# A change to a kernel

A Trainium2 kernel in raw Bass. Each change is traced through the code before it is run; then its result is given, and at the end why.

## The inputs

From the reference program:

~~~python
kernel_name = 'mk_gnn_preln_d1_gnn_r64_07be55'
~~~

The reference program's inputs, by name, type and shape:

~~~text
x: float32 [100000, 64]
src: int32 [50000]
dst: int32 [50000]
edge_attr_32: float32 [50000, 32]
L0_gnn_Wq: float32 [64, 128]
L0_gnn_bq: float32 [128]
L0_gnn_Wk: float32 [64, 128]
L0_gnn_bk: float32 [128]
L0_gnn_Wv: float32 [64, 128]
L0_gnn_bv: float32 [128]
L0_gnn_We: float32 [32, 128]
L0_gnn_Wp: float32 [128, 64]
L0_gnn_bp: float32 [64]
L0_gnn_ln1_g: float32 [64]
L0_gnn_ln1_b: float32 [64]
L0_gnn_ln2_g: float32 [64]
L0_gnn_ln2_b: float32 [64]
L0_gnn_W1: float32 [64, 64]
L0_gnn_b1: float32 [64]
L0_gnn_W2: float32 [64, 64]
L0_gnn_b2: float32 [64]
~~~

## The kernel

This version passes the check below. Parts that the changes do not touch are left out, as marked.

~~~python
import concourse.bass as bass
from concourse import mybir
from contextlib import ExitStack
def gnn_layer(nc, x, src, dst, eattr, Wq, bq, Wk, bk, Wv, bv, We, Wp, bp,
              g1, be1, g2, be2, W1, b1, W2, b2, ends, edge_rows, states, out):
    f32 = mybir.dt.float32
    i32 = mybir.dt.int32
    ALU = mybir.AluOpType
    ACT = mybir.ActivationFunctionType
    AX = mybir.AxisListType
    P = 128
    N, C = x.shape
    E, ED = eattr.shape
    H = 2
    HC = H * C
    NT, ET = 32, 8
    B = -(-E // (P * ET))
    EPP = B * ET
    PF = E // EPP
    EL = E - PF * EPP
    FULL_EA = EL // ET
    XT = 2 * ET
    ROWS = P * NT
    NB = -(-N // ROWS)
    LASTP = (N - (NB - 1) * ROWS) // NT
    NCH = NT // 8
    EPS = 1e-5
    FAR = float(2 ** 20)
    NEG = -1e30
    SW = HC + 2 * H
    assert NT == 2 * XT and PF == P - 1 and EL % ET == 0 and B % 2 == 1 and NB % 2 == 1
    assert (N - (NB - 1) * ROWS) % NT == 0
    KS = C + ED + 1
    KD = C + 1
    ctx = ExitStack()
    with ctx:
        def sb(name, shape, dt=f32):
            return ctx.enter_context(nc.sbuf_tensor(name, shape, dt))
        def pb(name, shape):
            return ctx.enter_context(nc.psum_tensor(name, shape, f32))
        def sem(name):
            return ctx.enter_context(nc.semaphore(name))
# ... lines 43 to 53 left out
        wq_s = sb("wq_s", [KD, HC])
        wkv_s = sb("wkv_s", [KS, 2, HC])
# ... lines 56 to 58 left out
        w1bd = sb("w1bd", [P, P])
# ... lines 60 to 81 left out
        DX = [sb(f"DX{i}", [P, NT, C]) for i in range(2)]
        DY = sb("DY", [P, NT, C])
        DO = [sb(f"DO{i}", [P, NT, C]) for i in range(2)]
        XO = [sb(f"XO{i}", [P, NT, C]) for i in range(2)]
        OUTS = sb("OUTS", [P, NCH, 8 * C])
# ... lines 87 to 97 left out
        G = [sb(f"G{i}", [P, XT, C]) for i in range(2)]
        X = [sb(f"X{i}", [P, XT, C]) for i in range(2)]
        XD = [sb(f"XD{i}", [P, ET, C]) for i in range(2)]
        Y = sb("Y", [P, XT, C])
        aug_s = [sb(f"aug_s{i}", [P, ET, KS]) for i in range(2)]
        aug_d = sb("aug_d", [P, ET, KD])
        HB = [sb(f"HB{i}", [P, ET, C]) for i in range(2)]
        OE = [sb(f"OE{i}", [P, ET, C]) for i in range(2)]
        OUTE = sb("OUTE", [P, 8 * C])
        rec = [sb(f"rec{i}", [P, ET, SW]) for i in range(2)]
# ... lines 108 to 114 left out
        OV = 2 * XT
        VN = OV + ET
# ... lines 117 to 119 left out
        srcT = DO[0][0:KS, 0:XT, :].rearrange("p (h t) c -> p h (t c)", h=2)
        dstT = DO[0][0:KD, XT:2 * XT, :].rearrange("p (h t) c -> p h (t c)", h=2)
        q_sb = DO[1][:, 0:XT, :].rearrange("p (h t) c -> p h (t c)", h=2)
        aggT = DO[1][:, XT:2 * XT, :].rearrange("p (h t) c -> p h (t c)", h=2)
        qk = DY[:, 0:XT, :].rearrange("p (t g) c -> p t (g c)", g=2)
        aggn = DY[:, XT:2 * XT, :].rearrange("p (t g) c -> p t (g c)", g=2)
# ... lines 126 to 130 left out
        rden = sb("rden", [P, 2, H, ET])
        z2e = sb("z2e", [P, 8 * C])
        z2eT = sb("z2eT", [P, 512])
# ... lines 134 to 152 left out
        tp = [pb(f"tp{i}", [P, 512]) for i in range(2)]
        k_ps = pb("k_ps", [P, 512])
        q_ps = pb("q_ps", [P, 512])
        v_ps = [pb(f"v_ps{i}", [P, 512]) for i in range(2)]
        hid_ps = pb("hid_ps", [P, 512])
# ... lines 158 to 192 left out
        eattr_in = [sem(f"eattr_in{i}") for i in range(2)]
        x_stats = sem("x_stats")
        x_sums = sem("x_sums")
        x_mean = sem("x_mean")
# ... lines 197 to 199 left out
        relued = sem("relued")
# ... lines 201 to 207 left out
        zsrc_ready = sem("zsrc_ready")
# ... lines 209 to 211 left out
        agg_T = sem("agg_T")
        src_ev, dst_ev = sem("src_ev"), sem("dst_ev")
        agg_ev = sem("agg_ev")
        q_mm, k_mm, v_mm = sem("q_mm"), sem("k_mm"), sem("v_mm")
        q_evac = sem("q_evac")
        qk_ready = sem("qk_ready")
# ... lines 218 to 225 left out
        rden_ready = sem("rden_ready")
        wv_ready = sem("wv_ready")
        chain = sem("chain")
        aggn_ready = sem("aggn_ready")
# ... lines 230 to 238 left out
        ze_ev = sem("ze_ev")
        hide_mm = sem("hide_mm")
# ... lines 241 to 265 left out
        f_out = sem("f_out")
        def wide(ap, n):
            return ap.unsqueeze(2).broadcast_to([ap.shape[0], ap.shape[1], n])
        def rows(ap, n):
            return ap.unsqueeze(1).broadcast_to([ap.shape[0], n, ap.shape[1]])
        def tiles(ap):
            return ap.rearrange("p (t c) -> p t c", c=C)
        def flat(ap):
            return ap.rearrange("p a t -> p (a t)")
        ea_main = eattr[0:PF * EPP, :].rearrange("(p t) c -> p t c", t=EPP)
        ea_last = eattr[PF * EPP:E, :].rearrange("(p t) c -> p t c", p=1)
        ECUT = PF // 16 * 16
        LCUT = LASTP // 16 * 16
        block = ctx.enter_context(nc.Block())
        @block.sync
        def _(sp):
            def load_nodes(d, par, tail=False, first=False):
                if not first:
                    sp.wait_ge(d_xused, d - 1)
                if tail:
                    xb = x[d * ROWS:N, :].rearrange("(p j) c -> p j c", j=NT)
                    sp.dma_start(DX[par][0:LCUT], xb[0:LCUT]).then_inc(d_in[par], 16)
                    sp.dma_start(DX[par][LCUT:LASTP], xb[LCUT:LASTP]).then_inc(d_in[par], 16)
                else:
                    xb = x[bass.ds(d * ROWS, ROWS), :].rearrange("(p j) c -> p j c", j=NT)
                    sp.dma_start(DX[par][0:P // 2], xb[0:P // 2]).then_inc(d_in[par], 16)
                    sp.dma_start(DX[par][P // 2:P], xb[P // 2:P]).then_inc(d_in[par], 16)
            def store_nodes(d, tail=False):
                for c in range(NCH):
                    sp.wait_ge(out_ready[c], d + 1)
                    t = slice(8 * c, 8 * c + 8)
                    if tail:
                        ob = out[d * ROWS:N, :].rearrange("(p j) c -> p j c", j=NT)[:, t]
                        sp.dma_start(ob[0:LCUT], tiles(OUTS[0:LCUT, c, :])).then_inc(stored[c], 16)
                        sp.dma_start(ob[LCUT:LASTP], tiles(OUTS[LCUT:LASTP, c, :]))\
                          .then_inc(stored[c], 16)
                    else:
                        ob = out[bass.ds(d * ROWS, ROWS), :].rearrange("(p j) c -> p j c", j=NT)
                        sp.dma_start(ob[:, t], tiles(OUTS[:, c, :])).then_inc(stored[c], 16)
            def load_edges(b, par, n, full=True, first=False):
                sp.wait_ge(ends_stored[par], 16 * n)
                if not first:
                    sp.wait_ge(relued, b - 1)
                sp.dma_start(X[par][:, :, :], ends[:, bass.ds(b * XT, XT), :])\
                  .then_inc(ends_in[par], 16)
                if not first:
                    sp.wait_ge(src_T, 2 * (b - 1))
                ea = aug_s[par][:, :, C:C + ED]
                sp.dma_start(ea[0:ECUT], ea_main[0:ECUT, bass.ds(b * ET, ET), :])\
                  .then_inc(eattr_in[par], 16)
                sp.dma_start(ea[ECUT:PF], ea_main[ECUT:PF, bass.ds(b * ET, ET), :])\
                  .then_inc(eattr_in[par], 16)
                sp.dma_start(ea[PF:P], ea_last[:, bass.ds(b * ET, ET) if full else slice(0, ET), :])\
                  .then_inc(eattr_in[par], 16)
            def load_targets(b, par, first=False):
                if not first:
                    sp.wait_ge(mlpe_mm, b - 1)
                sp.dma_start(XD[par][:, :, :], ends[:, bass.ds(b * XT + ET, ET), :])\
                  .then_inc(xd_in[par], 16)
            def store_targets(b):
                sp.wait_ge(oute_ready, b + 1)
                sp.dma_start(edge_rows[:, bass.ds(b * ET, ET), :], tiles(OUTE[:, :]))\
                  .then_inc(rows_stored, 16)
            def store_states(s, par):
                sp.wait_ge(chain, ET * (s + 1))
                sp.dma_start(states[:, bass.ds(s * ET, ET), :], rec[par][:, :, :])\
                  .then_inc(state_stored[par], 16)
# ... lines 333 to 383 left out
            store_nodes(NB - 1, tail=True)
            def step(s, par, n, load=True, targets=True, **kw):
                if load:
                    load_edges(s + 2, par, n + 1, **kw)
                load_targets(s, par, first=not targets)
                if targets:
                    store_targets(s - 2)
                store_states(s, par)
            step(0, 0, 1, targets=False)
            step(1, 1, 1, targets=False)
            SPLIT = (FULL_EA - 2) // 2
# ... lines 395 to 422 left out
            def tick(i, first=False):
                if not first:
                    pool.wait_ge(ticked, i)
                pool.tensor_tensor(ticks[:, 0:1], ticks[:, 1:2], ticks[:, 2:3], ALU.add)\
                    .then_inc(ticked, 1)
# ... lines 428 to 440 left out
            def keep_block(b, par, n, i):
                pool.wait_ge(gathered[par], 16 * XT * n)
                tick(i)
                pool.dma_start(ends[:, bass.ds(b * XT, XT), :], G[par][:, :, :])\
                    .then_inc(ends_stored[par], 16)
# ... lines 446 to 463 left out
            def fetch_rows(b, par, n, i, first=False):
                pool.wait_ge(rows_stored, 16 * (b + 1))
                if not first:
                    pool.wait_ge(scattered[par], 16 * ET * (n - 1))
                pool.tensor_copy(idx[par][:, 0:ET], scati[:, bass.ds(b * ET, ET)])\
                    .then_inc(idx_ready, 1)
                pool.wait_ge(idx_ready, B + b + 1)
                tick(i)
                pool.dma_start(G[par][:, 0:ET, :], edge_rows[:, bass.ds(b * ET, ET), :])\
                    .then_inc(rows_in[par], 16)
            def scatter_block(par, n, i):
                pool.wait_ge(rows_in[par], 16 * n)
                tick(i)
                for t in range(ET):
                    pool.indirect_dma_start(
                        out, bass.IndirectOffsetOnAxis(ap=idx[par][:, t:t + 1], axis=0),
                        G[par][:, t, :], None, bounds_check=last_row, oob_is_err=False)\
                        .then_inc(scattered[par], 16)
# ... lines 482 to 509 left out
        def _(pe):
            pe.wait_ge(consts_in, 16 * 21)
            pe.wait_ge(w_placed, 1)
            def fold(outp, m, i, n, edge):
                lc, lb, lo = pick[m]
                def r(t):
                    return flat(t[:, i:i + n, :])
                pe.matmul(outp, lc[:, :], r(gwqkv), start=True, stop=False)
                pe.matmul(outp, lb[:, :], r(wqkv), start=False, stop=False)
                if edge:
                    for a in range(n):
                        pe.matmul(outp[:, a * HC:(a + 1) * HC], place_edge[:, :], we[:, :],
                                  start=False, stop=False)
                pe.matmul(outp, lo[:, :], r(bqkv), start=False, stop=True)
# ... lines 524 to 529 left out
            def transposes(bank, m, srcs, done):
                for j, a in enumerate(srcs):
                    ins = pe.transpose(tp[bank][0:m, j * P:(j + 1) * P], a, ident[:, :])
                ins.then_inc(done, 1)
            def nodes_mlp(d, par, first=False):
                def turn(c):
                    pe.wait_ge(z2_ready[c], d + 1)
                    if c >= 2:
                        pe.wait_ge(z_ev[c - 2], d + 1)
                    elif not first:
                        pe.wait_ge(z_ev[c + 2], d)
                    transposes(c % 2, P, [z2[:, c, j * P:(j + 1) * P] for j in range(4)], z_T[c])
                def up(c):
                    pe.wait_ge(z_ev[c], d + 1)
                    if c >= 2:
                        pe.wait_ge(gelu_done[c - 2], d + 1)
                    pe.matmul(hid_b[c % 2][:, :], w1bd[:, :], z2T[:, c, :], start=True, stop=True)\
                      .then_inc(hid_mm[c], 1)
# ... lines 548 to 564 left out
                for c in range(NCH):
                    turn(c)
                    up(c)
                    if c:
                        down(c - 1)
                down(NCH - 1)
            nodes_mlp(0, 0, first=True)
            with pe.Fori(0, NB // 2) as k:
                nodes_mlp(2 * k + 1, 1)
                nodes_mlp(2 * k + 2, 0)
            for c in range(NCH):
                pe.wait_ge(out_ready[c], NB)
            def qkv(s, par, n, first=False):
                for h in range(2):
                    if h == 0:
                        pe.wait_ge(eattr_in[par], 48 * n)
                        pe.wait_ge(zsrc_ready, s + 1)
                        if not first:
                            pe.wait_ge(agg_ev, 2 * s)
                    else:
                        pe.wait_ge(src_ev, 2 * s + 1)
                    transposes(0, KS, [aug_s[par][:, 4 * h + j, :] for j in range(4)], src_T)
                    if h == 0:
                        pe.wait_ge(zdst_ready, s + 1)
                    else:
                        pe.wait_ge(dst_ev, 2 * s + 1)
                    transposes(1, KD, [aug_d[:, 4 * h + j, :] for j in range(4)], dst_T)
                    pe.wait_ge(src_ev, 2 * s + h + 1)
                    if not first:
                        pe.wait_ge(wv_ready, 2 * (s - 1) + h + 1)
                    for j in range(4):
                        ins = pe.matmul(v_ps[h][:, j * P:(j + 1) * P],
                                        srcT[:, h, j * P:(j + 1) * P],
                                        wkv_s[:, 1, :], start=True, stop=True)
                    ins.then_inc(v_mm, 1)
                    pe.wait_ge(dst_ev, 2 * s + h + 1)
                    if h or not first:
                        pe.wait_ge(q_evac, 2 * s + h)
                    for j in range(4):
                        ins = pe.matmul(q_ps[:, j * P:(j + 1) * P], dstT[:, h, j * P:(j + 1) * P],
                                        wq_s[:, :], start=True, stop=True)
                    ins.then_inc(q_mm, 1)
                    if h or not first:
                        pe.wait_ge(qk_ready, 2 * s + h)
                    for j in range(4):
                        ins = pe.matmul(k_ps[:, j * P:(j + 1) * P], srcT[:, h, j * P:(j + 1) * P],
                                        wkv_s[:, 0, :], start=True, stop=True)
                    ins.then_inc(k_mm, 1)
            def targets_mlp(s, par, n, qkv_done=True):
                if qkv_done:
                    pe.wait_ge(src_ev, 2 * s + 2)
                else:
                    pe.wait_ge(agg_ev, 2 * B)
                    pe.wait_ge(ze_ev, s - 2)
                pe.wait_ge(z2e_ready, s - 1)
                transposes(0, P, [z2e[:, j * P:(j + 1) * P] for j in range(4)], ze_T)
                pe.wait_ge(o_proj, s if qkv_done else B)
                if not qkv_done:
                    pe.wait_ge(oute_ready, s - 2)
                pe.wait_ge(xd_in[par], 16 * n)
                pe.matmul(res_ps[:, :], ones_row[:, :], flat(b2row[:, :, :]),
                          start=True, stop=False)
                pe.matmul(res_ps[:, :], ident[:, :], flat(XD[par][:, :, :]),
                          start=False, stop=False)
                pe.matmul(res_ps[:, :], ident[:, :], flat(OE[par][:, :, :]),
                          start=False, stop=False)
                pe.wait_ge(ze_ev, s - 1)
                pe.matmul(hid_ps[:, :], w1bd[:, :], z2eT[:, :], start=True, stop=True)\
                  .then_inc(hide_mm, 1)
                pe.wait_ge(gelue_done, s - 1)
                for j in range(4):
                    ins = pe.matmul(res_ps[:, j * P:(j + 1) * P], hide[:, j * P:(j + 1) * P],
                                    w2bd[:, :], start=False, stop=j == 3)
                ins.then_inc(mlpe_mm, 1)
            def project(s, mlp_before):
                pe.wait_ge(aggn_ready, s + 1)
                for h, bank in enumerate((1, 0)):
                    if mlp_before and bank == 0:
                        pe.wait_ge(ze_ev, s - 1)
                    transposes(bank, P, [aggn[:, 4 * h + j, :] for j in range(4)], agg_T)
                if mlp_before:
                    pe.wait_ge(oute_ready, s - 1)
                pe.matmul(res_ps[:, :], ones_row[:, :], flat(bprow[:, :, :]),
                          start=True, stop=False)
                for h in range(2):
                    pe.wait_ge(agg_ev, 2 * s + h + 1)
                    for j in range(4):
                        ins = pe.matmul(res_ps[:, (4 * h + j) * C:(4 * h + j + 1) * C],
                                        aggT[:, h, j * P:(j + 1) * P], wp[:, :],
                                        start=False, stop=h == 1 and j == 3)
                ins.then_inc(proj_mm, 1)
# ... lines 656 to 695 left out
        def _(act):
            def nodes_relu(d, par, c, early=False):
                if c % 2 == 0:
                    act.wait_ge(d_centered, 2 * d + c // 2 + 1)
                if c == 0:
                    act.wait_ge(d_rs, d + 1)
                    if not early:
                        act.wait_ge(d_xused, d - 1)
                for t in range(8 * c, 8 * c + 8):
                    ins = act.activation(DO[par][:, t, :], DY[:, t, :], ACT.Relu,
                                         scale=drs[:, t:t + 1])
                ins.then_inc(d_relued, 1)
            def nodes_step(d, par, relu=True, mlp=True, early=False):
                if relu:
                    act.wait_ge(d_xvar, d + 1)
                if mlp:
                    act.wait_ge(d_ovar, d)
                act.activation(dsd[:, :], dvars[:, :], ACT.Sqrt).then_inc(d_sd, 1)
                def turned(c):
                    act.wait_ge(z_T[c], d)
                    act.activation(z2T[:, c, :], tp[c % 2][:, :], ACT.Copy).then_inc(z_ev[c], 1)
                def out_chunk(c):
                    act.wait_ge(mlp_mm[c], d)
                    if not early:
                        act.wait_ge(stored[c], 16 * (d - 1))
                    act.activation(OUTS[:, c, :], res_b[c % 2][:, :], ACT.Copy)\
                       .then_inc(out_ready[c], 1)
                for c in range(NCH):
                    if relu:
                        nodes_relu(d, par, c, early)
                    if mlp and c == NCH // 2 - 1:
                        turned(0)
                if mlp:
                    for c in range(NCH):
                        if c:
                            turned(c)
                        if c >= 2:
                            out_chunk(c - 2)
                        act.wait_ge(hid_mm[c], d)
                        act.activation(hid[:, c, :], hid_b[c % 2][:, :], ACT.Gelu,
                                       bias=b1g[:, 0:1]).then_inc(gelu_done[c], 1)
                    out_chunk(NCH - 2)
                    out_chunk(NCH - 1)
            nodes_step(0, 0, mlp=False, early=True)
            nodes_step(1, 1, early=True)
            nodes_step(2, 0)
            with act.Fori(1, NB // 2) as k:
                nodes_step(2 * k + 1, 1)
                nodes_step(2 * k + 2, 0)
            nodes_step(NB, 1, relu=False)
            def evacuate_qkv(s):
                for h in range(2):
                    act.wait_ge(src_T, 2 * s + h + 1)
                    act.activation(srcT[:, h, :], tp[0][0:KS, :], ACT.Copy).then_inc(src_ev, 1)
                    act.wait_ge(dst_T, 2 * s + h + 1)
                    act.activation(dstT[:, h, :], tp[1][0:KD, :], ACT.Copy).then_inc(dst_ev, 1)
                    act.wait_ge(q_mm, 2 * s + h + 1)
                    act.activation(q_sb[:, h, :], q_ps[:, :], ACT.Copy).then_inc(q_evac, 1)
            def exps(s):
                act.wait_ge(ex_ready, s + 1)
                act.activation(cw[:, :, :, 1:ET + 1].rearrange("p a h t -> p (a h) t"),
                               ex[:, :, :, :].rearrange("p a h t -> p (a h) t"), ACT.Exp)\
                   .then_inc(cw_ready, 1)
            def relus(b, par):
                act.wait_ge(x_mean, b + 1)
                for t in range(XT):
                    ins = act.activation(Y[:, t, :], X[par][:, t, :], ACT.Relu,
                                         bias=nmean[:, t:t + 1])
                ins.then_inc(relued, 1)
            def turned(s):
                act.wait_ge(ze_T, s - 1)
                act.activation(z2eT[:, :], tp[0][:, :], ACT.Copy).then_inc(ze_ev, 1)
            def mlp(s, early=False):
                act.wait_ge(hide_mm, s - 1)
                act.activation(hide[:, :], hid_ps[:, :], ACT.Gelu, bias=b1g[:, 0:1])\
                   .then_inc(gelue_done, 1)
                act.wait_ge(mlpe_mm, s - 1)
                if not early:
                    act.wait_ge(rows_stored, 16 * (s - 2))
                act.activation(OUTE[:, :], res_ps[:, :], ACT.Copy).then_inc(oute_ready, 1)
            def roots(s, norms=True, targets=True):
                if norms:
                    act.wait_ge(y_var, s + 2)
                if targets:
                    act.wait_ge(o_var, s)
                act.activation(sd[:, :], vars_[:, :], ACT.Sqrt).then_inc(sd_ready, 1)
            def project(s):
                for h in range(2):
                    act.wait_ge(agg_T, 2 * s + h + 1)
                    act.activation(aggT[:, h, :], tp[1 - h][:, :], ACT.Copy).then_inc(agg_ev, 1)
            def step(s, par, with_mlp=True, early=False, norms=True, targets=True):
                evacuate_qkv(s)
                if with_mlp:
                    turned(s)
                if norms:
                    relus(s + 1, 1 - par)
                exps(s)
                if with_mlp:
                    mlp(s, early)
                roots(s, norms, targets)
                project(s)
            relus(0, 0)
            roots(-1, targets=False)
            step(0, 0, with_mlp=False, targets=False)
            step(1, 1, with_mlp=False)
            step(2, 0, early=True)
            step(3, 1)
            with act.Fori(2, B // 2) as k:
                step(2 * k, 0)
                step(2 * k + 1, 1)
            step(B - 1, 0, norms=False)
            turned(B)
# ... lines 808 to 817 left out
            act.wait_ge(f_zT, 1)
            act.activation(fzT[:, 0, :], v_ps[0][0:C, 0:P], ACT.Copy).then_inc(f_zev, 1)
            act.wait_ge(f_hid, 1)
            act.activation(fzT[:, 1, :], v_ps[1][0:C, P:2 * P], ACT.Gelu, bias=b1g[0:C, 0:1])\
               .then_inc(f_gelu, 1)
        @block.vector
        def _(dve):
            linked = [0]
            def link(ins):
                linked[0] += 1
                ins.then_inc(link_done, 1)
                dve.wait_ge(link_done, linked[0])
# ... lines 830 to 890 left out
            for h in range(2):
                a, z = h * C, (h + 1) * C
                dve.tensor_copy(w1bd[a:z, a:z], tp[0][a:z, 0:C])
            dve.tensor_tensor(b1g[:, :], b1col[:, :], hid_ps[:, 0:1], ALU.add).then_inc(w_ready, 1)
            def variances(st, w, sums, diff2, n, mean_to=None, mean_done=None, factor=0.5):
                dve.tensor_tensor(w[:, 1, :], st[:, :, 1], st[:, :, 4], ALU.subtract)
# ... lines 897 to 907 left out
            def nodes_statistics(d, par, n):
                dve.wait_ge(d_in[par], 32 * n)
                for t in range(NT):
                    ins = dve.bn_stats(dst_x[:, t, :], DX[par][:, t, :])
                ins.then_inc(d_xstats, 1)
            def nodes_bias(d, par):
                for c in range(NCH):
                    dve.wait_ge(d_relued, NCH * d + c + 1)
                    o = DO[par][:, 8 * c:8 * c + 8, :]
                    ins = dve.tensor_tensor(o, o, rows(bp_b[:, :], 8), ALU.add)
                ins.then_inc(d_biased, 1)
            def nodes_variances(d):
                dve.wait_ge(d_xstats, d + 1)
                variances(dst_x, dsm, d_xsums, d_xdiff2, d + 1, dmean[:, :], d_mean)\
                    .then_inc(d_xv64, 1)
                dve.wait_ge(d_xv64, d + 1)
                dve.tensor_scalar(dvars[:, 0:NT], dsm[:, 3, :], 1.0 / C, EPS, ALU.mult, ALU.add)\
                   .then_inc(d_xvar, 1)
            def nodes_second(d, par, early=False):
                dve.wait_ge(d_biased, d + 1)
                for t in range(NT):
                    ins = dve.bn_stats(dst_o[:, t, :], DO[par][:, t, :])
                ins.then_inc(d_ostats, 1)
                if not early:
                    dve.wait_ge(mlp_mm[NCH - 1], d - 1)
                dve.wait_ge(d_ostats, d + 1)
                variances(dst_o, dsm2, d_osums, d_odiff2, d + 1).then_inc(d_ov64, 1)
# ... lines 935 to 939 left out
            def nodes_center(d, par):
                dve.wait_ge(d_mean, d + 1)
                for a, z in ((0, NT // 2), (NT // 2, NT)):
                    dve.tensor_tensor(DY[:, a:z, :], DX[par][:, a:z, :], wide(dmean[:, a:z], C),
                                      ALU.subtract).then_inc(d_centered, 1)
            def nodes_roots(d):
                dve.wait_ge(d_sd, d + 1)
                dve.reciprocal(drs[:, :], dsd[:, :]).then_inc(d_rs, 1)
                dve.wait_ge(d_rs, d + 1)
            def nodes_z(d, par):
                for c in range(NCH):
                    dve.tensor_tensor(tiles(z2[:, c, :]), DO[par][:, 8 * c:8 * c + 8, :],
                                      wide(drs[:, NT + 8 * c:NT + 8 * c + 8], C), ALU.mult)\
                       .then_inc(z2_ready[c], 1)
            def nodes_step(d, par, n, early=False):
                nodes_statistics(d, par, n)
                nodes_bias(d - 1, 1 - par)
                nodes_variances(d)
                nodes_second(d - 1, 1 - par, early)
                nodes_center(d, par)
                nodes_roots(d)
                nodes_z(d - 1, 1 - par)
# ... lines 962 to 974 left out
            def inverse_roots(s):
                dve.wait_ge(sd_ready, s + 2)
                dve.reciprocal(rs[:, :], sd[:, :]).then_inc(rs_ready, 1)
                dve.wait_ge(rs_ready, s + 2)
            def x_statistics(b, par, a, z):
                for t in range(a, z):
                    ins = dve.bn_stats(xst[:, t, :], X[par][:, t, :])
                if z == XT:
                    ins.then_inc(x_stats, 1)
            def x_variances(b):
                dve.wait_ge(x_stats, b + 1)
                variances(xst, sm, x_sums, x_diff2, b + 1, nmean[:, :], x_mean, -0.5)\
                    .then_inc(x_v64, 1)
            def x_eps(b):
                dve.wait_ge(x_v64, b + 1)
                dve.tensor_scalar(vars_[:, 0:XT], sm[:, 3, :], 1.0 / C, EPS, ALU.mult, ALU.add)\
                   .then_inc(x_var, 1)
            def y_statistics(b, ts):
                for t in ts:
                    ins = dve.bn_stats(yst[:, t, :], Y[:, t, :])
                if ts[-1] == XT - 1:
                    ins.then_inc(y_stats, 1)
            def y_variances(b):
                dve.wait_ge(x_var, b + 1)
                dve.tensor_scalar(sm2[:, 0, :], vars_[:, 0:XT], EPS, None, ALU.mult)
                dve.wait_ge(y_stats, b + 1)
                variances(yst, sm2, y_sums, y_diff2, b + 1).then_inc(y_v64, 1)
                dve.wait_ge(y_v64, b + 1)
                dve.scalar_tensor_tensor(vars_[:, XT:OV], sm2[:, 3, :], 1.0 / C, sm2[:, 0, :],
                                         ALU.mult, ALU.add).then_inc(y_var, 1)
            def scale_rows(b, par):
                dve.tensor_tensor(aug_s[par][:, :, 0:C], Y[:, 0:ET, :],
                                  wide(rs[:, XT:XT + ET], C), ALU.mult).then_inc(zsrc_ready, 1)
                dve.tensor_tensor(aug_d[:, :, 0:C], Y[:, ET:XT, :],
                                  wide(rs[:, XT + ET:OV], C), ALU.mult).then_inc(zdst_ready, 1)
            def residual_rows(b, par):
                dve.tensor_tensor(HB[par][:, :, :], Y[:, ET:XT, :], wide(rs[:, ET:XT], C),
                                  ALU.mult).then_inc(h_ready, 1)
            def o_variances(s):
                dve.wait_ge(o_stats, s + 1)
                variances(ost, sm3, o_sums, o_diff2, s + 1).then_inc(o_v64, 1)
                dve.wait_ge(o_v64, s + 1)
                dve.tensor_scalar(vars_[:, OV:VN], sm3[:, 3, :], 1.0 / C, EPS, ALU.mult, ALU.add)\
                   .then_inc(o_var, 1)
            def z_second(s, par):
                dve.tensor_tensor(tiles(z2e[:, :]), OE[par][:, :, :], wide(rs[:, OV:VN], C),
                                  ALU.mult).then_inc(z2e_ready, 1)
            def products(s, h):
                dve.wait_ge(q_evac, 2 * s + h + 1)
                dve.wait_ge(k_mm, 2 * s + h + 1)
                dve.tensor_tensor(qk[:, 4 * h:4 * h + 4, :].rearrange("p t c -> p (t c)"),
                                  k_ps[:, :], q_sb[:, h, :], ALU.mult).then_inc(qk_ready, 1)
            def scores(s, par):
                dve.tensor_copy(alpha[:, :, 0:1], mx[1 - par][:, :, ET:ET + 1])
                dve.wait_ge(qk_ready, 2 * s + 2)
                dve.tensor_reduce(alpha[:, :, 1:ET + 1].rearrange("p h t -> p t h"),
                                  qk[:, :, :].rearrange("p t (h c) -> p t h c", h=H),
                                  AX.X, ALU.add).then_inc(alpha_ready, 1)
            def maxima(s, par):
                dve.wait_ge(alpha_ready, s + 1)
                dve.tensor_tensor_scan(flat(mx[par][:, :, :]),
                                       keepm[:, bass.ds(s, 1), :, :]
                                       .rearrange("p b h t -> p (b h t)"),
                                       flat(alpha[:, :, :]), NEG, ALU.add, ALU.max)\
                   .then_inc(mx_ready, 1)
            def exponents(s, par):
                m = mx[par]
                dve.wait_ge(mx_ready, s + 1)
                dve.tensor_tensor(ex[:, 0, :, :], m[:, :, 0:ET], m[:, :, 1:ET + 1],
                                  ALU.subtract).then_inc(mx_diff, 1)
                dve.tensor_tensor(ex[:, 1, :, :], alpha[:, :, 1:ET + 1], m[:, :, 1:ET + 1],
                                  ALU.subtract)
                dve.wait_ge(mx_diff, s + 1)
                dve.tensor_tensor(ex[:, 0, :, :], ex[:, 0, :, :],
                                  keepm[:, bass.ds(s, 1), :, 1:ET + 1]
                                  .rearrange("p b h t -> p (b h) t"), ALU.add)\
                   .then_inc(ex_ready, 1)
            def weighted_values(s, par, stores):
                R = rec[par]
                dve.wait_ge(cw_ready, s + 1)
                dve.tensor_copy(cw[:, 1, :, 0:1], den[1 - par][:, :, ET:ET + 1])\
                   .then_inc(den_prev_in, 1)
                if stores is not None:
                    dve.wait_ge(state_stored[par], 16 * stores)
                for h in range(2):
                    dve.wait_ge(v_mm, 2 * s + h + 1)
                    for g in range(H):
                        ins = dve.tensor_tensor(
                            R[:, 4 * h:4 * h + 4, g * C:(g + 1) * C],
                            v_ps[h][:, :].rearrange("p (t c) -> p t c", c=HC)
                            [:, :, g * C:(g + 1) * C],
                            wide(cw[:, 1, g, 1 + 4 * h:5 + 4 * h], C), ALU.mult)
                    ins.then_inc(wv_ready, 1)
                    if h == 0:
                        dve.wait_ge(den_prev_in, s + 1)
                        dve.tensor_tensor_scan(flat(den[par][:, :, :]), flat(cw[:, 0, :, :]),
                                               flat(cw[:, 1, :, :]), 0.0, ALU.mult, ALU.add)\
                           .then_inc(den_ready, 1)
            def sums(s, par, between):
                R = rec[par]
                dve.wait_ge(den_ready, s + 1)
                dve.tensor_scalar(rden[:, 0, :, :], den[par][:, :, 1:ET + 1], 1e-8,
                                  None, ALU.add).then_inc(den_eps, 1)
                dve.tensor_copy(R[:, :, HC:HC + H].rearrange("p t h -> p h t"),
                                mx[par][:, :, 1:ET + 1])
                dve.tensor_copy(R[:, :, HC + H:SW].rearrange("p t h -> p h t"),
                                den[par][:, :, 1:ET + 1])
                dve.wait_ge(den_eps, s + 1)
                dve.reciprocal(rden[:, 1, :, :], rden[:, 0, :, :]).then_inc(rden_ready, 1)
                dve.wait_ge(wv_ready, 2 * s + 2)
                for t in range(ET):
                    prev = rec[1 - par][:, ET - 1, :] if t == 0 else R[:, t - 1, :]
                    if t > 0:
                        dve.wait_ge(chain, ET * s + t)
                    for h in range(H):
                        a, z = h * C, (h + 1) * C
                        ins = dve.scalar_tensor_tensor(R[:, t, a:z], prev[:, a:z],
                                                       cw[:, 0, h, t + 1:t + 2], R[:, t, a:z],
                                                       ALU.mult, ALU.add)
                    ins.then_inc(chain, 1)
                    between(t)
            def averages(s, par):
                dve.wait_ge(chain, ET * (s + 1))
                dve.wait_ge(rden_ready, s + 1)
                for g in range(H):
                    a, z = g * C, (g + 1) * C
                    ins = dve.tensor_tensor(aggn[:, :, a:z], rec[par][:, :, a:z],
                                            wide(rden[:, 1, g, :], C), ALU.mult)
                ins.then_inc(aggn_ready, 1)
            def add_projection(s, par, first):
                if not first:
                    dve.wait_ge(mlpe_mm, s - 1)
                dve.wait_ge(h_ready, s + 1)
                dve.wait_ge(proj_mm, s + 1)
                dve.tensor_tensor(OE[par][:, :, :], tiles(res_ps[:, :]), HB[par][:, :, :],
                                  ALU.add).then_inc(o_proj, 1)
                dve.wait_ge(o_proj, s + 1)
                for t in range(ET):
                    ins = dve.bn_stats(ost[:, t, :], OE[par][:, t, :])
                ins.then_inc(o_stats, 1)
            def step(s, par, n=None, stores=None, early=False, norms=True, targets=True):
                b = s + 1
                if norms:
                    dve.wait_ge(ends_in[1 - par], 16 * n)
                    x_statistics(b, 1 - par, 0, XT)
                    x_variances(b)
                products(s, 0)
                if norms:
                    x_eps(b)
                products(s, 1)
                scores(s, par)
                if targets:
                    o_variances(s - 1)
                maxima(s, par)
                exponents(s, par)
                weighted_values(s, par, stores)
                if norms:
                    dve.wait_ge(relued, b + 1)
                sums(s, par, (lambda t: y_statistics(b, (2 * t, 2 * t + 1))) if norms
                     else lambda t: None)
                if norms:
                    y_variances(b)
                averages(s, par)
                inverse_roots(s)
                if norms:
                    scale_rows(b, 1 - par)
                if targets:
                    z_second(s - 1, 1 - par)
                if norms:
                    residual_rows(b, 1 - par)
                add_projection(s, par, early)
            dve.wait_ge(ends_in[0], 16)
            x_statistics(0, 0, 0, XT)
            x_variances(0)
            x_eps(0)
            dve.wait_ge(relued, 1)
            y_statistics(0, range(XT))
            y_variances(0)
            inverse_roots(-1)
            scale_rows(0, 0)
            residual_rows(0, 0)
            step(0, 0, 1, early=True, targets=False)
            step(1, 1, 2, early=True)
            with dve.Fori(1, B // 2) as k:
                step(2 * k, 0, k + 1, stores=k)
                step(2 * k + 1, 1, k + 2, stores=k)
            step(B - 1, 0, stores=B // 2, norms=False)
            o_variances(B - 1)
            inverse_roots(B)
            z_second(B - 1, 0)
            steps = [0]
            def flink(ins, to=None):
                if to is None:
                    steps[0] += 1
                    ins.then_inc(f_link, 1)
                    dve.wait_ge(f_link, steps[0])
                else:
                    ins.then_inc(to, 1)
# ... lines 1173 to 1237 left out
_W = ["Wq", "bq", "Wk", "bk", "Wv", "bv", "We", "Wp", "bp", "ln1_g", "ln1_b", "ln2_g", "ln2_b",
      "W1", "b1", "W2", "b2"]
_INS = ["x", "src", "dst", "edge_attr_32"] + [f"L0_gnn_{n}" for n in _W]
def kernel(**inputs):
# ... lines 1242 to 1248 left out
    for name in _INS:
        a = _np.ascontiguousarray(inputs[name])
        arrays[f"in_{name}"] = a
        args.append(nc.dram_tensor(f"in_{name}", a.shape, _mybir.dt.from_np(a.dtype),
# ... lines 1253 to 1256 left out
    ends = nc.dram_tensor("ends", (128, 2 * per, c), f32, kind="Internal").ap()
    edge_rows = nc.dram_tensor("edge_rows", (128, per, c), f32, kind="Internal").ap()
    states = nc.dram_tensor("states", (128, per, 2 * c + 4), f32, kind="Internal").ap()
    out = nc.dram_tensor("out_0", (n, c), f32, kind="ExternalOutput").ap()
# ... lines 1261 to 1264 left out
~~~

## The check

Each version is built for the chip and then run in the instruction-level simulator with its race detector on. The run must end, and the outputs must be finite and agree with the reference within bounds. A version can fail by a data race, a semaphore race, a deadlock, NaN or inf, wrong values, a read of memory that it has not written, or a refusal by the build. The simulator fills memory that was never written with NaN and refuses most reads of bytes that still belong to an earlier tile. The race detector takes semaphore waits and drains, with what follows from them, as order. Queue order serves between TensorE's matmuls and transposes, except in the row-tile case below; on another engine it does not order a compute instruction's write after an earlier compute instruction's read, whatever the distance. It also counts as data races, when nothing orders them, two engines on one PSUM bank and 32-partition quadrant, reads included; two matmuls from different row tiles of one tiling mode into one bank and quadrant; and two Pool instructions in which different Q7 cores both read or both write the same 16 partitions, the cores being counted from each operand's start partition. A wait on an engine's compute instruction covers its earlier compute instructions. Most reads of SBUF or PSUM bytes last written under another tensor's name are refused, padding included.

## Change 1, to the kernel above

~~~diff
--- before.py
+++ after.py
@@ -575,21 +575,36 @@
             for c in range(NCH):
                 pe.wait_ge(out_ready[c], NB)
             def qkv(s, par, n, first=False):
+                pe.wait_ge(eattr_in[par], 48 * n)
+                pe.wait_ge(zsrc_ready, s + 1)
+                if not first:
+                    pe.wait_ge(agg_ev, 2 * s)
                 for h in range(2):
-                    if h == 0:
-                        pe.wait_ge(eattr_in[par], 48 * n)
-                        pe.wait_ge(zsrc_ready, s + 1)
-                        if not first:
-                            pe.wait_ge(agg_ev, 2 * s)
-                    else:
+                    if h:
                         pe.wait_ge(src_ev, 2 * s + 1)
                     transposes(0, KS, [aug_s[par][:, 4 * h + j, :] for j in range(4)], src_T)
-                    if h == 0:
+                    if h:
+                        pe.wait_ge(dst_ev, 2 * s + 1)
+                    else:
                         pe.wait_ge(zdst_ready, s + 1)
-                    else:
-                        pe.wait_ge(dst_ev, 2 * s + 1)
                     transposes(1, KD, [aug_d[:, 4 * h + j, :] for j in range(4)], dst_T)
+                def q(h):
+                    pe.wait_ge(dst_ev, 2 * s + h + 1)
+                    if h or not first:
+                        pe.wait_ge(q_evac, 2 * s + h)
+                    for j in range(4):
+                        ins = pe.matmul(q_ps[:, j * P:(j + 1) * P], dstT[:, h, j * P:(j + 1) * P],
+                                        wq_s[:, :], start=True, stop=True)
+                    ins.then_inc(q_mm, 1)
+                def k(h):
                     pe.wait_ge(src_ev, 2 * s + h + 1)
+                    if h or not first:
+                        pe.wait_ge(qk_ready, 2 * s + h)
+                    for j in range(4):
+                        ins = pe.matmul(k_ps[:, j * P:(j + 1) * P], srcT[:, h, j * P:(j + 1) * P],
+                                        wkv_s[:, 0, :], start=True, stop=True)
+                    ins.then_inc(k_mm, 1)
+                def v(h):
                     if not first:
                         pe.wait_ge(wv_ready, 2 * (s - 1) + h + 1)
                     for j in range(4):
@@ -597,19 +612,12 @@
                                         srcT[:, h, j * P:(j + 1) * P],
                                         wkv_s[:, 1, :], start=True, stop=True)
                     ins.then_inc(v_mm, 1)
-                    pe.wait_ge(dst_ev, 2 * s + h + 1)
-                    if h or not first:
-                        pe.wait_ge(q_evac, 2 * s + h)
-                    for j in range(4):
-                        ins = pe.matmul(q_ps[:, j * P:(j + 1) * P], dstT[:, h, j * P:(j + 1) * P],
-                                        wq_s[:, :], start=True, stop=True)
-                    ins.then_inc(q_mm, 1)
-                    if h or not first:
-                        pe.wait_ge(qk_ready, 2 * s + h)
-                    for j in range(4):
-                        ins = pe.matmul(k_ps[:, j * P:(j + 1) * P], srcT[:, h, j * P:(j + 1) * P],
-                                        wkv_s[:, 0, :], start=True, stop=True)
-                    ins.then_inc(k_mm, 1)
+                q(0)
+                k(0)
+                q(1)
+                v(0)
+                k(1)
+                v(1)
             def targets_mlp(s, par, n, qkv_done=True):
                 if qkv_done:
                     pe.wait_ge(src_ev, 2 * s + 2)
@@ -618,6 +626,9 @@
                     pe.wait_ge(ze_ev, s - 2)
                 pe.wait_ge(z2e_ready, s - 1)
                 transposes(0, P, [z2e[:, j * P:(j + 1) * P] for j in range(4)], ze_T)
+                pe.wait_ge(ze_ev, s - 1)
+                pe.matmul(hid_ps[:, :], w1bd[:, :], z2eT[:, :], start=True, stop=True)\
+                  .then_inc(hide_mm, 1)
                 pe.wait_ge(o_proj, s if qkv_done else B)
                 if not qkv_done:
                     pe.wait_ge(oute_ready, s - 2)
@@ -628,17 +639,14 @@
                           start=False, stop=False)
                 pe.matmul(res_ps[:, :], ident[:, :], flat(OE[par][:, :, :]),
                           start=False, stop=False)
-                pe.wait_ge(ze_ev, s - 1)
-                pe.matmul(hid_ps[:, :], w1bd[:, :], z2eT[:, :], start=True, stop=True)\
-                  .then_inc(hide_mm, 1)
                 pe.wait_ge(gelue_done, s - 1)
                 for j in range(4):
                     ins = pe.matmul(res_ps[:, j * P:(j + 1) * P], hide[:, j * P:(j + 1) * P],
                                     w2bd[:, :], start=False, stop=j == 3)
                 ins.then_inc(mlpe_mm, 1)
             def project(s, mlp_before):
-                pe.wait_ge(aggn_ready, s + 1)
                 for h, bank in enumerate((1, 0)):
+                    pe.wait_ge(aggn_ready, 2 * s + h + 1)
                     if mlp_before and bank == 0:
                         pe.wait_ge(ze_ev, s - 1)
                     transposes(bank, P, [aggn[:, 4 * h + j, :] for j in range(4)], agg_T)
@@ -721,19 +729,19 @@
                     act.activation(OUTS[:, c, :], res_b[c % 2][:, :], ACT.Copy)\
                        .then_inc(out_ready[c], 1)
                 for c in range(NCH):
-                    if relu:
-                        nodes_relu(d, par, c, early)
-                    if mlp and c == NCH // 2 - 1:
-                        turned(0)
-                if mlp:
-                    for c in range(NCH):
-                        if c:
-                            turned(c)
+                    if relu and c < NCH // 2:
+                        nodes_relu(d, par, 2 * c, early)
+                    if mlp:
+                        turned(c)
                         if c >= 2:
                             out_chunk(c - 2)
+                    if relu and c < NCH // 2:
+                        nodes_relu(d, par, 2 * c + 1, early)
+                    if mlp:
                         act.wait_ge(hid_mm[c], d)
                         act.activation(hid[:, c, :], hid_b[c % 2][:, :], ACT.Gelu,
                                        bias=b1g[:, 0:1]).then_inc(gelu_done[c], 1)
+                if mlp:
                     out_chunk(NCH - 2)
                     out_chunk(NCH - 1)
             nodes_step(0, 0, mlp=False, early=True)
@@ -749,6 +757,7 @@
                     act.activation(srcT[:, h, :], tp[0][0:KS, :], ACT.Copy).then_inc(src_ev, 1)
                     act.wait_ge(dst_T, 2 * s + h + 1)
                     act.activation(dstT[:, h, :], tp[1][0:KD, :], ACT.Copy).then_inc(dst_ev, 1)
+                for h in range(2):
                     act.wait_ge(q_mm, 2 * s + h + 1)
                     act.activation(q_sb[:, h, :], q_ps[:, :], ACT.Copy).then_inc(q_evac, 1)
             def exps(s):
@@ -756,9 +765,10 @@
                 act.activation(cw[:, :, :, 1:ET + 1].rearrange("p a h t -> p (a h) t"),
                                ex[:, :, :, :].rearrange("p a h t -> p (a h) t"), ACT.Exp)\
                    .then_inc(cw_ready, 1)
-            def relus(b, par):
-                act.wait_ge(x_mean, b + 1)
-                for t in range(XT):
+            def relus(b, par, half):
+                if half == 0:
+                    act.wait_ge(x_mean, b + 1)
+                for t in range(half * ET, (half + 1) * ET):
                     ins = act.activation(Y[:, t, :], X[par][:, t, :], ACT.Relu,
                                          bias=nmean[:, t:t + 1])
                 ins.then_inc(relued, 1)
@@ -779,22 +789,25 @@
                 if targets:
                     act.wait_ge(o_var, s)
                 act.activation(sd[:, :], vars_[:, :], ACT.Sqrt).then_inc(sd_ready, 1)
-            def project(s):
-                for h in range(2):
-                    act.wait_ge(agg_T, 2 * s + h + 1)
-                    act.activation(aggT[:, h, :], tp[1 - h][:, :], ACT.Copy).then_inc(agg_ev, 1)
+            def project(s, h):
+                act.wait_ge(agg_T, 2 * s + h + 1)
+                act.activation(aggT[:, h, :], tp[1 - h][:, :], ACT.Copy).then_inc(agg_ev, 1)
             def step(s, par, with_mlp=True, early=False, norms=True, targets=True):
                 evacuate_qkv(s)
                 if with_mlp:
                     turned(s)
                 if norms:
-                    relus(s + 1, 1 - par)
+                    relus(s + 1, 1 - par, 0)
                 exps(s)
+                if norms:
+                    relus(s + 1, 1 - par, 1)
                 if with_mlp:
                     mlp(s, early)
+                project(s, 0)
                 roots(s, norms, targets)
-                project(s)
-            relus(0, 0)
+                project(s, 1)
+            relus(0, 0, 0)
+            relus(0, 0, 1)
             roots(-1, targets=False)
             step(0, 0, with_mlp=False, targets=False)
             step(1, 1, with_mlp=False)
@@ -991,6 +1004,8 @@
                    .then_inc(x_var, 1)
             def y_statistics(b, ts):
                 for t in ts:
+                    if t % ET == 0:
+                        dve.wait_ge(relued, 2 * b + t // ET + 1)
                     ins = dve.bn_stats(yst[:, t, :], Y[:, t, :])
                 if ts[-1] == XT - 1:
                     ins.then_inc(y_stats, 1)
@@ -1070,6 +1085,17 @@
                         dve.tensor_tensor_scan(flat(den[par][:, :, :]), flat(cw[:, 0, :, :]),
                                                flat(cw[:, 1, :, :]), 0.0, ALU.mult, ALU.add)\
                            .then_inc(den_ready, 1)
+            def averages(s, par, half):
+                R = rec[par]
+                dve.wait_ge(chain, ET * s + 4 * half + 4)
+                if half == 0:
+                    dve.wait_ge(rden_ready, s + 1)
+                t = slice(4 * half, 4 * half + 4)
+                for g in range(H):
+                    a, z = g * C, (g + 1) * C
+                    ins = dve.tensor_tensor(aggn[:, t, a:z], R[:, t, a:z],
+                                            wide(rden[:, 1, g, t], C), ALU.mult)
+                ins.then_inc(aggn_ready, 1)
             def sums(s, par, between):
                 R = rec[par]
                 dve.wait_ge(den_ready, s + 1)
@@ -1093,14 +1119,8 @@
                                                        ALU.mult, ALU.add)
                     ins.then_inc(chain, 1)
                     between(t)
-            def averages(s, par):
-                dve.wait_ge(chain, ET * (s + 1))
-                dve.wait_ge(rden_ready, s + 1)
-                for g in range(H):
-                    a, z = g * C, (g + 1) * C
-                    ins = dve.tensor_tensor(aggn[:, :, a:z], rec[par][:, :, a:z],
-                                            wide(rden[:, 1, g, :], C), ALU.mult)
-                ins.then_inc(aggn_ready, 1)
+                    if t == 3:
+                        averages(s, par, 0)
             def add_projection(s, par, first):
                 if not first:
                     dve.wait_ge(mlpe_mm, s - 1)
@@ -1118,6 +1138,8 @@
                     dve.wait_ge(ends_in[1 - par], 16 * n)
                     x_statistics(b, 1 - par, 0, XT)
                     x_variances(b)
+                if targets:
+                    add_projection(s - 1, 1 - par, early)
                 products(s, 0)
                 if norms:
                     x_eps(b)
@@ -1128,13 +1150,11 @@
                 maxima(s, par)
                 exponents(s, par)
                 weighted_values(s, par, stores)
-                if norms:
-                    dve.wait_ge(relued, b + 1)
                 sums(s, par, (lambda t: y_statistics(b, (2 * t, 2 * t + 1))) if norms
                      else lambda t: None)
                 if norms:
                     y_variances(b)
-                averages(s, par)
+                averages(s, par, 1)
                 inverse_roots(s)
                 if norms:
                     scale_rows(b, 1 - par)
@@ -1142,12 +1162,10 @@
                     z_second(s - 1, 1 - par)
                 if norms:
                     residual_rows(b, 1 - par)
-                add_projection(s, par, early)
             dve.wait_ge(ends_in[0], 16)
             x_statistics(0, 0, 0, XT)
             x_variances(0)
             x_eps(0)
-            dve.wait_ge(relued, 1)
             y_statistics(0, range(XT))
             y_variances(0)
             inverse_roots(-1)
@@ -1155,10 +1173,13 @@
             residual_rows(0, 0)
             step(0, 0, 1, early=True, targets=False)
             step(1, 1, 2, early=True)
-            with dve.Fori(1, B // 2) as k:
+            step(2, 0, 2, stores=1, early=True)
+            step(3, 1, 3, stores=1)
+            with dve.Fori(2, B // 2) as k:
                 step(2 * k, 0, k + 1, stores=k)
                 step(2 * k + 1, 1, k + 2, stores=k)
             step(B - 1, 0, stores=B // 2, norms=False)
+            add_projection(B - 1, 0, False)
             o_variances(B - 1)
             inverse_roots(B)
             z_second(B - 1, 0)
~~~

### Trace

1. Hunks in order.
- PE `qkv`: both transposes first, then q(0), k(0), q(1), v(0), k(1), v(1). Touches tp[0], tp[1], q_ps, k_ps, v_ps and src_ev, dst_ev, q_evac, qk_ready, wv_ready.
- PE `targets_mlp`: the hid_ps matmul moves ahead of the o_proj wait.
- PE `project`: `aggn_ready` now counts two per step.
- ACT `nodes_step`: relu chunks interleave with `turned`, `out_chunk` and Gelu.
- ACT `evacuate_qkv`: q copies follow all transposed copies.
- ACT `relus`: split into halves of 8 tiles, each ending in `.then_inc(relued, 1)`. `project` is split around `roots`, and the prologue calls both halves.
- DVE `y_statistics`: waits relued `2 * b + t // ET + 1`; the old relued waits are removed.
- DVE `averages`: split into halves, half 0 after t == 3 of the chain.
- DVE `add_projection`: moved to the next step. Steps 2 and 3 are peeled, and one call is added after step B-1.

2. `qkv`, step s. Does h=1 overwrite tp[0] or tp[1] before evacuation? `pe.wait_ge(src_ev, 2 * s + 1)` and `pe.wait_ge(dst_ev, 2 * s + 1)` precede it. q(0) waits dst_ev 2s+1 and q_evac 2s; q(1) waits dst_ev 2s+2 and q_evac 2s+1. ACT copies q_ps after both dst copies, which PE enables before q(0), so no cycle forms. k(h) waits src_ev 2s+h+1 and qk_ready 2s+h. v(h) has lost its own src_ev wait, but v(0) follows k(0) and v(1) follows k(1) on PE, and each k waits for that same src_ev. v_ps reuse keeps its wv_ready wait.

3. `targets_mlp`. hid_ps is now written before res_ps. Its last reader is the previous Gelu, covered by the earlier trip's `pe.wait_ge(gelue_done, ...)` on PE. z2eT is covered by `pe.wait_ge(ze_ev, s - 1)`. For z2eT reuse, ACT's later `turned` follows the earlier trip's hide_mm wait. Closed.

4. ACT node phase, NCH = 4. New order: relu0, turned0, relu1, gelu0; relu2, turned1, relu3, gelu1; turned2, out0, gelu2; turned3, out1, gelu3; out2, out3. Can turned(0) block something it depends on? It needs z2 of node block d-1, which DVE makes after `nodes_roots(d)`; that needs d_sd, issued by ACT before any relu. `nodes_bias(d)`, which needs all four relus, belongs to DVE step d+1. PE turn(2) needs z_ev[0] and up(2) needs gelu_done[0], both already issued. `down` is left out, but mlp_mm[0] was already needed before gelu2 in the old order. No cycle appears in printed lines. DY reuse stays ordered by DVE's wait for d_relued 4(d+1).

5. `averages` and `project`. aggn_ready reaches 2s+1 after t=3 and 2s+2 after the second half; PE waits 2s+h+1. Tiles 0..3 feed bank 1 and tiles 4..7 feed bank 0, matching the halves. Does half 0 of step s overwrite aggn while PE still transposes step s-1? DVE step s first runs `add_projection(s - 1, ...)` with `dve.wait_ge(proj_mm, s)`, and proj_mm sits on a later PE matmul. Ordered.
ACT runs project(s, 0), roots, project(s, 1). roots waits y_var s+2, which DVE issues without agg_ev; the second half of averages follows on DVE and needs no ACT work from project(s, 1). No deadlock.

6. `add_projection` moved. Step 1 runs it for 0 (early), step 2 for 1 (early), step 3 for 2 with mlpe_mm >= 1, matching the old waits. HB for s is read in DVE step s+1 ahead of `residual_rows(s+2)`, on the same parity. o_stats for s-1 is issued before `o_variances(s - 1)`. The last call, B-1, precedes `o_variances(B - 1)`. Peeled values: step 2 has n=2, stores=1 and step 3 has n=3, stores=1, equal to k=1 of the old loop.

7. `relued`, consumer by consumer. Producer: block b brings the count from 2b to 2b+2. DVE `y_statistics(b)` waits 2b+1 at t=0 and 2b+2 at t=8: right. The other printed consumer is SP `load_edges`, untouched: `sp.wait_ge(relued, b - 1)` before `sp.dma_start(X[par][:, :, :], ends[...])`. That number was right for one increment per block: b-1 meant block b-2 was done. With two per block, the full count would be 2(b-1). Does another wait cover the gap?

8. Middle trip, SP step s, load_edges(s+2) overwriting X[s % 2] last read by block s. SP has just finished step s-1, whose `store_states` waits `chain` >= 8s. On DVE in step s-1, between(4) calls y_statistics(s, (8, 9)) and waits relued >= 2s+2 before chain steps t=5..7 can issue. So chain 8s implies both relu halves of block s are done. For s >= 1 the stale constant is harmless; the order comes through chain.

9. First trip, s=0: `step(0, 0, 1, targets=False)` calls load_edges(2, 0, 2). No store_states precedes it. Waits before the X[0] DMA: ends_stored[0] >= 32 and relued >= 1. The preceding `store_nodes(NB - 1, tail=True)` waits out_ready, whose increments come from ACT's nodes_step(NB), ahead of relus(0, 0, 0); it says nothing about the relus.
ACT: relus(0, 0, 0) reads X[0] tiles 0..7 and increments relued to 1. relus(0, 0, 1) then reads X[0] tiles 8..15 as `act.activation(Y[:, t, :], X[par][:, t, :], ...)` and raises it to 2. SP is released at 1, so the DMA writes all 16 tiles of X[0] with nothing ordering it against eight ACT reads.

10. Can ends_stored[0] >= 32 supply the order? It comes from Pool's `keep_block`, whose printed waits are gathered and ticked. `gather_block` and SP's preceding lines are left out. No printed Pool wait involves relued, and the SP wait on relued stands there as the guard for the X buffer. The `src_T` wait in load_edges comes after the X DMA, so it cannot help. DVE's reads of X[0] are covered, since x_mean precedes the relus.

11. Y reuse, for completeness: relus(s+1, ..., 0) writes Y after x_mean s+2, which DVE issues after scale_rows and residual_rows for block s. z2e reuse: z_second follows sd_ready s+2, which follows ACT's ze_T wait. Both ordered.

12. Weighing: deadlock paths and PSUM banks close in the printed lines. The split doubles relued's rate while SP's threshold stays at b-1. Chain hides this from step 1 on, but load_edges(2) has no such cover. The expected first failure is a data race on X[0] between the SP DMA for block 2 and ACT's second relu half of block 0. Each wait is met by a determined count, so the forecast is a data race and not a semaphore race.

Verdict before the run: it fails with a data race (chance of passing: 6 in 100).

### Result

The version failed with a data race.

~~~text
RaceCondition: Single-core race (core 0)
WRITE(X0) without proper synchronization with prior op READ(X0) which is Activation instruction #1135, but this WRITE is only synchronized with Activation instructions through #1134. The current op is SDMA packets on HWDGE queue of SP (qSPDynamicHW) engines 0,1,2,3,4,5,6,7,8,9,10,11,12,13,14,15 (#190 on engine 0).
Prior Instruction I-2227 : ACT Activation out=[dt.float32@Y_set+512:[[1024, 128], [1, 64]]] in=[dt.float32@X0_set+512:[[1024, 128], [1, 64]], dt.float32@nmean_set+8:[[16, 128], [1, 1]], 1, 0] func=ActivationFunctionType.Relu 
Current Instruction I-222 :  SP DMACopy wait:S[relued]>=1 out=[dt.float32@X0_set:[[1024, 128], [1, 1024]]] in=[dt.float32@ends_set+2048:[[50176, 128], [1, 1024]]] queue=qSPDynamicHW mode=Copy oob_is_err=True cce_op=AluOpType.bypass single_packet=False ant_dge_precooked=True  update:S[ends_in0]+=16
~~~

## Trying a fix

Step 9 of the trace found this fault: `wait:S[relued]>=1` releases the whole-X0 write of `load_edges(2, 0, 2)`, covering Activation only through #1134. Read #1135, at X0 offset 512, is tile 8, first of the second half. Two increments per block require `2 * (b - 1)`.

~~~diff
--- before.py
+++ after.py
@@ -306,5 +306,5 @@
                 sp.wait_ge(ends_stored[par], 16 * n)
                 if not first:
-                    sp.wait_ge(relued, b - 1)
+                    sp.wait_ge(relued, 2 * (b - 1))
                 sp.dma_start(X[par][:, :, :], ends[:, bass.ds(b * XT, XT), :])\
                   .then_inc(ends_in[par], 16)
~~~

Block b reuses the buffer of block b-2, whose second relu half brings `relued` to 2(b-1); for b = 2 the DMA now waits for 2. Both prologue halves precede anything that needs block 2, and later trips already reach this count through `chain`, so no cycle appears. All increments come from ACT in order, so no semaphore race is expected. Left-out consumers of `aggn_ready` or `relued`, or a second fault behind the first, remain the risk. Chance of passing: 86 in 100.

The patched version passed the check.

The patched version passed, so waiting for both halves of block b-2 removes the race in `load_edges`; it was not run on a chip. The patch cures the fault: it waits for the last read of the buffer and adds no order beyond that. From `load_edges(3, ...)` on, `chain` already implies the count, so only the load of block 2 gives up an overlap, which was the race. The reordered hunks passed together, not one by one.

## Why change 1 failed

The deciding rule, that a wait covers an engine's work only up to the counted increment, shows in the code and the message. Before the change the single increment came after all 16 tiles of a block, so the old threshold covered the whole buffer. A run on a chip could read wrong data: the Trainium skill (Trainium Architecture — The Big Picture) says that engines synchronize only through semaphores and that unsynced concurrent access to the same memory is a real hazard; not run there.

The trace in hindsight. Step 9 decided it. Step 8 holds on recount: `chain` >= 8s follows chain tiles that DVE issues after `between(4)`, whose `y_statistics` waits `relued` >= 2s+2, so later blocks had cover that block 2's load lacked. Step 10 rested on left-out `gather_block` and SP lines; the message settles that doubt, since it finds no ordering through `ends_stored`. No second fault showed. The patched version keeps the reordered `qkv`, the split `averages` and the moved `add_projection`, and it passed in the simulator; step 4 rested in part on `down`, which is left out.

To carry over. When a change makes a producer increment a semaphore more often per block, recompute the threshold of every waiter on it, unchanged ones on other engines included, and test the first trip, where waits that cover later trips may not yet exist.
